# A change to a kernel

A Trainium2 kernel in Tile for eight cores. Each change is traced through the code before it is run; then its result is given, and at the end why.

## The inputs

From the reference program:

~~~python
kernel_name = 'mk_adaln_ffn_d1_seqx_r8_f404a4'
~~~

The reference program's inputs, by name, type and shape, before any split over the cores:

~~~text
x: bfloat16 [128, 32, 512]
cond_128: bfloat16 [128, 128]
fside_S_0: bfloat16 [32]
L0_cond_weight: bfloat16 [32, 8, 9]
L0_cond_c_weight: bfloat16 [32, 128]
L0_ffn_w_gate: bfloat16 [1376, 512]
L0_ffn_w_up: bfloat16 [1376, 512]
L0_ffn_w_down: bfloat16 [512, 1376]
~~~

## The kernel

This version passes the check below.

~~~python
import concourse.bass as bass
import concourse.tile as tile
from concourse import mybir
from concourse.libnrt import PhysicalAddress, get_dma_mask_from_physical
from concourse.replica_groups import logical_to_physical_core_id
BF = mybir.dt.bfloat16
F16 = mybir.dt.float16
F32 = mybir.dt.float32
ALU = mybir.AluOpType
ACTF = mybir.ActivationFunctionType
ET = mybir.EngineType
X = mybir.AxisListType.X
MAGIC = 1536.0
NT = 4
PB = 1280
BLOCKED = (1, 2)
H = 512
INTER = 1376
PADI = 1408
CH = 43
CW = 8 * CH
KT = 11
KA = 6
CORES = ("core_a", "core_b", "hbm")
def input_shard_spec():
    return {
        "x": (CORES, None, None),
        "cond_128": (CORES, None),
        "L0_ffn_w_gate": (CORES, None),
        "L0_ffn_w_up": (CORES, None),
        "L0_ffn_w_down": (CORES, None),
    }
WAVES = [(t, lo, lo + 256) for t in range(3) for lo in (0, 256)]
QUADS = [(t, cb, hb) for t in (3,) for cb in range(2) for hb in range(2)]
NW = 2 + 2 * 4 + len(QUADS)
def kernel(tc, ins, outs):
    nc = tc.nc
    x, cond, fside = ins["x"], ins["cond_128"], ins["fside_S_0"]
    cw, ccw = ins["L0_cond_weight"], ins["L0_cond_c_weight"]
    wg, wu, wd = ins["L0_ffn_w_gate"], ins["L0_ffn_w_up"], ins["L0_ffn_w_down"]
    V, S, P, T = nc.vector, nc.scalar, nc.gpsimd, nc.tensor
    ov = outs[0][:, :, :].rearrange("(r t j) c l -> t (j c) r l", r=8, t=NT)
    with (
        tc.sbuf_pool(name="sb", bufs=1) as sb,
        tc.sbuf_pool(name="work", bufs=2) as wk,
        tc.psum_pool(name="ps", bufs=2) as ps,
    ):
        wl = [sb.tile([128, 8, 2 * 4 * CH], BF, name=f"wl{c}") for c in range(4)]
        wdl = sb.tile([128, 8, 12 * 64], BF, name="wdl")
        rx = [sb.tile([128, 8, hi - lo], BF, name=f"rx{i}") for i, (_, lo, hi) in enumerate(WAVES)]
        rt = [sb.tile([128, 8, 256], BF, name=f"rt{t}{cb}") for t in (3,) for cb in range(2)]
        rq = [rt[cb][64 * hb : 64 * hb + 64] for t, cb, hb in QUADS]
        oq = [sb.tile([128, 128], BF, name=f"oq{t}{cb}{hb}") for t, cb, hb in QUADS]
        with (
            tc.collective(
                replica_groups=[list(range(8))],
                shared_outs=[*[w[:] for w in wl], wdl[:], *[r[:] for r in rx], *[r[:] for r in rt]],
                sems=4 + NW,
            ) as cc,
            tc.manual_schedule(engines={ET.PE, ET.DVE, ET.Activation, ET.SP, ET.Pool}),
        ):
            wraw = sb.tile([86, 4, H], BF, name="wraw")
            x3 = sb.tile([96, 16, 520], BF, name="x3")
            wdraw = sb.tile([64, INTER], BF, name="wdraw")
            xt = sb.tile([128, 3, H], BF, name="xt")
            xg = sb.tile([128, 2, 2, 128], BF, name="xg")
            cwr = sb.tile([32, 8, 9], BF, name="cwr")
            condr = sb.tile([16, 128], BF, name="condr")
            ccr = sb.tile([32, 128], BF, name="ccr")
            biasw = sb.tile([128, 32], BF, name="biasw")
            def load_w(eng, w, a, gu):
                eng.dma_start(wraw[:, 2 * gu + a, :], w[86 * a : 86 * a + 86, :])
            def load_x(eng, t, n0, n1):
                eng.dma_start(
                    x3[32 * t : 32 * t + 32, n0:n1, 4 - t : 516 - t],
                    x[n0:n1, :, :].rearrange("n c l -> c n l"),
                )
            idf = sb.tile([128, 128], F32, name="idf")
            gmask = sb.tile([32, 4], F32, name="gmask")
            dummy = sb.tile([128, 1], F32, name="dummy")
            ones = sb.tile([128, 4], BF, name="ones")
            idb = sb.tile([128, 128], BF, name="idb")
            idh = sb.tile([128, 128], F16, name="idh")
            zer = sb.tile([128, H], BF, name="zer")
            load_w(nc.sync, wg, 0, 0)
            load_w(nc.sync, wu, 0, 1)
            nc.sync.dma_start(cwr[:], cw[:, :, :])
            V.memset(zer[:], 0.0)
            for t in range(3):
                rows = slice(32 * t, 32 * t + 32)
                V.memset(x3[rows, :, 0 : 4 - t], 0.0)
                V.memset(x3[rows, :, 516 - t : 520], 0.0)
            V.memset(dummy[:], 0.0)
            V.memset(biasw[:], 0.0)
            V.memset(ones[:], 1.0)
            load_x(nc.sync, 0, 0, 4)
            load_x(nc.sync, 1, 0, 4)
            load_x(nc.sync, 2, 0, 4)
            for n0, n1 in ((4, 8), (8, 12), (12, 16)):
                for t in range(3):
                    load_x(nc.sync, t, n0, n1)
            S.activation(dummy[:], dummy[:], ACTF.Silu)
            P.memset(gmask[:], 1.0)
            P.memset(idf[:], 0.0)
            P.affine_select(
                out=gmask[:], in_=gmask[:], compare_op=ALU.is_ge, fill=0.0, base=0,
                pattern=[[-8, 4]], channel_multiplier=1,
            )
            P.affine_select(
                out=idf[:], in_=idf[:], compare_op=ALU.not_equal, fill=1.0, base=0,
                pattern=[[-1, 128]], channel_multiplier=1,
            )
            P.affine_select(
                out=gmask[:], in_=gmask[:], compare_op=ALU.is_ge, fill=0.0, base=7,
                pattern=[[8, 4]], channel_multiplier=-1,
            )
            nc.gpsimd.dma_start(condr[:], cond[:, :])
            nc.gpsimd.dma_start(ccr[:], ccw[:, :])
            nc.gpsimd.dma_start(biasw[0:1, :], fside[:].rearrange("(a c) -> a c", a=1))
            V.tensor_copy(idb[:], idf[:])
            V.tensor_copy(idh[:], idf[:])
            wam = sb.tile([86, 2, 2], F32, name="wam")
            wsc = sb.tile([86, 2, 2], F32, name="wsc")
            winv = sb.tile([86, 2, 2], F32, name="winv")
            wq16 = sb.tile([86, 4, H], F16, name="wq16")
            wq = sb.tile([86, 4, H], BF, name="wq")
            mine = sb.tile([128, 4, 2, 4, CH], BF, name="mine")
            def w_max(p, gu, eng=V):
                eng.tensor_reduce(
                    wam[:, p, gu : gu + 1], wraw[:, 2 * gu + p, :], axis=X, op=ALU.max, apply_absolute_value=True
                )
            def w_scale(p):
                V.tensor_scalar(wsc[:, p, :], wam[:, p, :], 1.0 / 127.0, 1e-8, op0=ALU.mult, op1=ALU.max)
                V.reciprocal(winv[:, p, :], wsc[:, p, :])
            def w_round(p, gu, eng):
                a = 2 * gu + p
                if eng is S:
                    S.activation(wq16[:, a, :], wraw[:, a, :], ACTF.Copy, bias=MAGIC, scale=winv[:, p, gu : gu + 1])
                else:
                    eng.tensor_scalar(
                        wq16[:, a, :], wraw[:, a, :], winv[:, p, gu : gu + 1], MAGIC, op0=ALU.mult, op1=ALU.add
                    )
            def w_dequant(p, gu, eng):
                a = 2 * gu + p
                eng.tensor_scalar(
                    wq[:, a, :], wq16[:, a, :], -MAGIC, wsc[:, p, gu : gu + 1], op0=ALU.add, op1=ALU.mult
                )
            pws = {}
            def w_transpose(p, gu):
                a = 2 * gu + p
                pw = ps.tile([128, 4, 86], BF, tag="tp", name="pw")
                for k in range(4):
                    T.transpose(pw[:, k, :], wq[:, a, 128 * k : 128 * k + 128], idb[0:86, 0:86])
                pws[p, gu] = pw
            def w_evac(p, gu, hf, copy):
                copy(mine[:, 2 * p + hf, gu, :, :], pws[p, gu][:, :, CH * hf : CH * hf + CH])
            def w_evac2(p, gu, copy):
                src = pws[p, gu][:].rearrange("p k (hf j) -> p hf k j", hf=2)
                copy(mine[:, 2 * p : 2 * p + 2, gu, :, :], src)
            def w_send(*cs):
                for c in cs:
                    cc.remote_dma_broadcast_einops(
                        wl[c][:], mine[:, c].rearrange("p g k j -> p (g k j)"),
                        remote_sem=cc.sems[c], local_sem=cc.sems[6], repeat="R p f -> S p R f",
                    )
                    cc.wait_inc(cc.sems[c], 16, acquire=[wl[c][:]])
            def w_send0(gu):
                cols = slice(4 * CH * gu, 4 * CH * gu + 4 * CH)
                cc.remote_dma_broadcast_einops(
                    wl[0][:, :, cols], mine[:, 0, gu].rearrange("p k j -> p (k j)"),
                    remote_sem=cc.sems[7 * gu], local_sem=cc.sems[6], repeat="R p f -> S p R f",
                )
                cc.wait_inc(cc.sems[7 * gu], 16, acquire=[wl[0][:, :, cols]])
            def keep_warm(n):
                warm = ps.tile([128, H], F32, tag="u", name="warm")
                for _ in range(n):
                    T.matmul(warm[:], zer[:, 0:128], zer[:], start=True, stop=True)
            w3 = sb.tile([96, 3, 32], BF, name="w3")
            wexp = sb.tile([32, 9, 4, 8], BF, name="wexp")
            ctT = sb.tile([128, 48], BF, name="ctT")
            ctx = sb.tile([128, NT], F32, name="ctx")
            p3s = []
            def conv_weights():
                V.tensor_tensor(
                    wexp[:],
                    cwr[:].rearrange("o c t -> o t c").unsqueeze(2).broadcast_to([32, 9, 4, 8]),
                    gmask[:].unsqueeze(1).unsqueeze(3).broadcast_to([32, 9, 4, 8]),
                    op=ALU.mult,
                )
                p3 = ps.tile([96, 3, 32], BF, tag="dn", name="p3")
                for m in range(3):
                    T.transpose(
                        p3[:, m, :], wexp[:, 3 * m : 3 * m + 3].rearrange("o t g c -> o (t g c)"), idb[0:32, 0:32]
                    )
                S.copy(w3[:], p3[:])
            pcs = []
            def context_t():
                pc = ps.tile([128, 48], BF, tag="tp", name="pc")
                T.transpose(pc[:, 0:16], condr[:], idb[0:16, 0:16])
                T.transpose(pc[:, 16:48], ccr[:], idb[0:32, 0:32])
                pcs.append(pc)
            def context_evac():
                S.copy(ctT[:], pcs[0][:])
            def context():
                pctx = ps.tile([128, NT], F32, tag="u", name="pctx")
                cview = ctT[:, 0:16].rearrange("d (t j) -> d j t", j=4)
                for j in range(4):
                    T.matmul(pctx[32 * j : 32 * j + 32, :], ctT[:, 16:48], cview[:, j, :], start=True, stop=False)
                    T.matmul(pctx[32 * j : 32 * j + 32, :], biasw[:], ones[:], start=False, stop=True)
                S.copy(ctx[:], pctx[:])
            xam = sb.tile([128, NT], F32, name="xam")
            sx = sb.tile([128, NT], F32, name="sx")
            epsx = sb.tile([128, NT], F32, name="epsx")
            xinv = sb.tile([128, NT], F32, name="xinv")
            xqT = [sb.tile([128, 4, 128], BF, name=f"xqT{t}") for t in range(NT)]
            xq = [sb.tile([128, H], F16, name=f"xq{t}") for t in range(NT)]
            xc = [sb.tile([128, H], F32, name=f"xc{t}") for t in range(NT)]
            pcvs, pxs = {}, {}
            def conv(t, lo=0, hi=3):
                if lo == 0:
                    pcvs[t] = ps.tile([128, H], F32, tag=("dn", "dn", "g", "dn")[t], name="pcv")
                pcv = pcvs[t]
                for m in range(lo, hi):
                    for j in range(4):
                        T.matmul(
                            pcv[32 * j : 32 * j + 32, :], w3[:, m, :], x3[:, 4 * t + j, 3 * m : 3 * m + 512],
                            start=(m == 0), stop=(m == 2),
                        )
            def x_bias(t):
                S.activation(xc[t][:], pcvs[t][:], ACTF.Identity, bias=ctx[:, t : t + 1])
            def x_max(t):
                V.tensor_reduce(xam[:, t : t + 1], xc[t][:], axis=X, op=ALU.max, apply_absolute_value=True)
            def x_scale(t):
                c1 = slice(t, t + 1)
                V.tensor_scalar(sx[:, c1], xam[:, c1], 1.0 / 127.0, 1e-8, op0=ALU.mult, op1=ALU.max)
            def x_recip(t):
                V.reciprocal(xinv[:, t : t + 1], sx[:, t : t + 1])
            def x_round(t, eng):
                eng.tensor_scalar(xq[t][:], xc[t][:], xinv[:, t : t + 1], MAGIC, op0=ALU.mult, op1=ALU.add)
            def x_round_half(t, i):
                c = slice(256 * i, 256 * i + 256)
                V.tensor_scalar(xq[t][:, c], xc[t][:, c], xinv[:, t : t + 1], MAGIC, op0=ALU.mult, op1=ALU.add)
            def x_transpose_half(t, i):
                px = ps.tile([128, 2, 128], F16, tag="tp", name="pxh")
                for k in range(2):
                    T.transpose(px[:, k, :], xq[t][:, 128 * (2 * i + k) : 128 * (2 * i + k) + 128], idh[:])
                S.activation(xqT[t][:, 2 * i : 2 * i + 2], px[:], ACTF.Copy, bias=-MAGIC)
            def x_transpose(t):
                px = ps.tile([128, 4, 128], F16, tag="tp", name="px")
                for k in range(4):
                    T.transpose(px[:, k, :], xq[t][:, 128 * k : 128 * k + 128], idh[:])
                pxs[t] = px
            def x_evac(t):
                S.activation(xqT[t][:, 0:2], pxs[t][:, 0:2], ACTF.Copy, bias=-MAGIC)
                S.activation(xqT[t][:, 2:4], pxs[t][:, 2:4], ACTF.Copy, bias=-MAGIC)
            dam = sb.tile([64, 1], F32, name="dam")
            dsc = sb.tile([64, 1], F32, name="dsc")
            dinv = sb.tile([64, 1], F32, name="dinv")
            dq16 = sb.tile([64, INTER], F16, name="dq16")
            dq = sb.tile([64, PADI], BF, name="dq")
            dmine = sb.tile([128, 2, 32, 12], BF, name="dmine")
            dam4 = sb.tile([64, 4], F32, name="dam4")
            def d_max4(i):
                V.tensor_reduce(
                    dam4[:, i : i + 1], wdraw[:, CW * i : CW * i + CW], axis=X, op=ALU.max, apply_absolute_value=True
                )
            def d_max():
                V.tensor_reduce(dam[:], dam4[:], axis=X, op=ALU.max)
            def d_scale():
                V.tensor_scalar(dsc[:], dam[:], 1.0 / 127.0, 1e-8, op0=ALU.mult, op1=ALU.max)
                V.reciprocal(dinv[:], dsc[:])
            def d_quant():
                P.tensor_scalar(dq16[:], wdraw[:], dinv[:], MAGIC, op0=ALU.mult, op1=ALU.add)
                P.tensor_scalar(
                    dq[:, 0:INTER].rearrange("p (c r j) -> p c r j", c=4, r=8),
                    dq16[:].rearrange("p (r c j) -> p c r j", c=4, r=8),
                    -MAGIC, dsc[:], op0=ALU.add, op1=ALU.mult,
                )
            dsum = sb.tile([64, 4], F32, name="dsum")
            djunk = sb.tile([64, INTER], BF, name="djunk")
            def d_sum():
                S.activation(djunk[:], dq[:, 0:INTER], ACTF.Copy, accum_out=dsum[:, 0:1])
            def d_parts():
                for i in range(3):
                    part = dq[:, INTER + i : INTER + i + 1]
                    P.tensor_scalar(part, dsum[:, i : i + 1], -1.0, None, op0=ALU.mult)
                    if i < 2:
                        P.tensor_tensor(dsum[:, i + 1 : i + 2], dsum[:, i : i + 1], part, op=ALU.add)
            tbd = sb.tile([64, 4, 32, 12], BF, name="tbd")
            def d_blocks():
                pairs = tbd[:].bitcast(F32).rearrange("p q j m -> p m q j")
                V.transpose(pairs[:, 0:5], dq[:, 0:PB].bitcast(F32).rearrange("p (m q j) -> p m q j", m=5, q=4))
                V.transpose(tbd[:, 0:3, :, 10], dq[:, PB : PB + 96].rearrange("p (q j) -> p q j", q=3))
            def d_block_last():
                V.transpose(tbd[:, 3, :, 10], dq[:, PB + 96 : PADI])
            def d_spread(copy, lo, hi):
                for i in range(lo, hi):
                    q, b = i // 2, i % 2
                    to = dmine[32 * q : 32 * q + 32, b].rearrange("i j k -> i (j k)")
                    frm = tbd[32 * b : 32 * b + 32, q].rearrange("i j k -> i (j k)")
                    copy(to.bitcast(F32), frm.bitcast(F32))
            def d_send():
                cc.remote_dma_broadcast_einops(
                    wdl[:], dmine[:].rearrange("p b j k -> p (b j k)"), remote_sem=cc.sems[4], local_sem=cc.sems[6], repeat="R p f -> S p R f"
                )
                cc.wait_inc(cc.sems[4], 16, acquire=[wdl[:]])
            h = [sb.tile([128, PADI], F32, name=f"h{t}") for t in range(NT)]
            ham = sb.tile([128, NT, 4], F32, name="ham")
            pus, sgs = {}, {}
            def gu_g(c, t):
                wv = wl[c][:].rearrange("p r (g k j) -> p g k r j", g=2, k=4)
                pg = ps.tile([128, CW], F32, tag="g", name="pg")
                for k in range(4):
                    T.matmul(pg[:], xqT[t][:, k, :], wv[:, 0, k], start=(k == 0), stop=(k == 3))
                sg = wk.tile([128, CW], F32, name="sg")
                sgs[c, t] = (pg, sg)
            def gu_silu(c, t):
                pg, sg = sgs[c, t]
                S.activation(sg[:], pg[:], ACTF.Silu, scale=sx[:, t : t + 1])
            def gu_u(c, t, inside=None):
                wv = wl[c][:].rearrange("p r (g k j) -> p g k r j", g=2, k=4)
                pu = ps.tile([128, CW], F32, tag="u", name="pu")
                for k in range(4):
                    if k == 1 and inside:
                        inside()
                    T.matmul(pu[:], xqT[t][:, k, :], wv[:, 1, k], start=(k == 0), stop=(k == 3))
                pus[c, t] = pu
            def gu_mm(c, t):
                gu_g(c, t)
                gu_silu(c, t)
                gu_u(c, t)
            def gu_mul(c, t):
                V.tensor_tensor(h[t][:, CW * c : CW * c + CW], pus[c, t][:], sgs[c, t][1][:], op=ALU.mult)
            def gu_max(c, t):
                V.tensor_reduce(
                    ham[:, t, c : c + 1], h[t][:, CW * c : CW * c + CW], axis=X, op=ALU.max, apply_absolute_value=True
                )
            def gu(c, t):
                gu_mm(c, t)
                gu_mul(c, t)
                gu_max(c, t)
            hscq = sb.tile([128, 2], F32, name="hscq")
            def spread(t):
                for hb in range(2):
                    rows = slice(64 * hb, 64 * hb + 64)
                    for g in range(2):
                        P.tensor_tensor(
                            hscq[64 * g : 64 * g + 64, hb : hb + 1], hs[rows, t : t + 1], sx[rows, t : t + 1],
                            op=ALU.mult,
                        )
            hm = sb.tile([128, NT], F32, name="hm")
            hpre = sb.tile([128, NT], F32, name="hpre")
            hs = sb.tile([128, NT], F32, name="hs")
            hsc = sb.tile([128, NT], F32, name="hsc")
            hinv = sb.tile([128, NT], F32, name="hinv")
            hq = [wk.tile([128, PADI], F16, name="hq") for t in range(NT)]
            hT = {t: sb.tile([128, KT, 128], BF, name=f"hT{t}") for t in (0, 3)}
            tb = [wk.tile([128, 4, 32, 12], F16, name="tb") for _ in BLOCKED]
            hD = {t: sb.tile([128, 4, 32, 12], F16, name=f"hD{t}") for t in BLOCKED}
            def kcols(ap, k):
                if k == KT - 1:
                    return ap[:, PB:PADI]
                lo = 256 * (k // 2) + k % 2
                return ap[:, lo : lo + 255 : 2]
            def lhs(t, k, b0=0, b1=4):
                if t not in BLOCKED:
                    return hT[t][:, k, 32 * b0 : 32 * b1]
                return hD[t][:].rearrange("p b j k -> p k (b j)")[:, k, 32 * b0 : 32 * b1]
            def h_blocks(t, q0=0, q1=4):
                n = BLOCKED.index(t)
                pairs = tb[n][:].bitcast(F32).rearrange("p q j m -> p m q j")
                frm = hq[t][:, 0:PB].bitcast(F32).rearrange("p (m q j) -> p m q j", m=5, q=4)
                V.transpose(pairs[:, 0:5, q0:q1], frm[:, :, q0:q1])
                V.transpose(tb[n][:, q0:q1, :, 10], hq[t][:, PB + 32 * q0 : PB + 32 * q1].rearrange("p (q j) -> p q j", j=32))
            def h_spread(t, copy, lo, hi):
                n = BLOCKED.index(t)
                for i in range(lo, hi):
                    q, b = i // 4, i % 4
                    to = hD[t][32 * q : 32 * q + 32, b].rearrange("i j k -> i (j k)")
                    frm = tb[n][32 * b : 32 * b + 32, q].rearrange("i j k -> i (j k)")
                    copy(to.bitcast(F32), frm.bitcast(F32))
            def h_max3(t):
                V.tensor_reduce(hm[:, t : t + 1], ham[:, t, 0:3], axis=X, op=ALU.max)
            def h_pre(t):
                c1 = slice(t, t + 1)
                V.tensor_scalar(hpre[:, c1], hm[:, c1], 1.0 / 127.0, epsx[:, c1], op0=ALU.mult, op1=ALU.max)
            def h_scale(t):
                c1 = slice(t, t + 1)
                V.tensor_scalar(hs[:, c1], ham[:, t, 3:4], 1.0 / 127.0, hpre[:, c1], op0=ALU.mult, op1=ALU.max)
                if t == NT - 1:
                    spread(t)
            def h_recip(t):
                V.reciprocal(hinv[:, t : t + 1], hs[:, t : t + 1])
            Q1, Q2 = 768, PADI
            def h_round(t):
                c1 = slice(t, t + 1)
                if t < NT - 1:
                    V.tensor_tensor(hsc[:, c1], hs[:, c1], sx[:, c1], op=ALU.mult)
                if t < 2:
                    half = PADI // 2
                    S.activation(hq[t][:, half:], h[t][:, half:], ACTF.Copy, bias=MAGIC, scale=hinv[:, c1])
                    P.tensor_scalar(hq[t][:, 0:half], h[t][:, 0:half], hinv[:, c1], MAGIC, op0=ALU.mult, op1=ALU.add)
                    return
                if t == 2:
                    S.activation(hq[t][:, 512:], h[t][:, 512:], ACTF.Copy, bias=MAGIC, scale=hinv[:, c1])
                    P.tensor_scalar(
                        hq[t][:, 0:512], h[t][:, 0:512], hinv[:, c1], MAGIC, op0=ALU.mult, op1=ALU.add
                    )
                    return
                S.activation(hq[t][:, Q1:Q2], h[t][:, Q1:Q2], ACTF.Copy, bias=MAGIC, scale=hinv[:, c1])
                for a, b in ((0, 256), (256, Q1)):
                    V.tensor_scalar(hq[t][:, a:b], h[t][:, a:b], hinv[:, c1], MAGIC, op0=ALU.mult, op1=ALU.add)
            pts = {}
            def h_transpose(t):
                tags = ("tp", "tp")
                for i, (lo, hi) in enumerate(((0, KA), (KA, KT))):
                    pt = ps.tile([128, KA, 128], F16, tag=tags[i], name="pt")
                    for k in range(lo, hi):
                        T.transpose(pt[:, k - lo, :], kcols(hq[t], k), idh[:])
                    pts[t, i] = pt
            def h_evac_a(t):
                V.tensor_scalar(hT[t][:, 0:KA, :], pts[t, 0][:], MAGIC, 127.0, op0=ALU.subtract, op1=ALU.min)
            def h_evac_b(t):
                S.activation(hT[t][:, KA:KT, :], pts[t, 1][:, 0 : KT - KA, :], ACTF.Copy, bias=-MAGIC)
            PIECES = ((0, 1), (1, 3), (3, 6), (6, 8), (8, 11))
            def h_transpose_last(t):
                for i, (lo, hi) in enumerate(PIECES):
                    pt = ps.tile([128, hi - lo, 128], F16, tag=("tp", "tp", "u", "u", "g")[i], name="ptl")
                    for k in range(lo, hi):
                        T.transpose(pt[:, k - lo, :], kcols(hq[t], k), idh[:])
                    pts[t, i] = pt
            def h_evac_last(t):
                for i, (lo, hi) in enumerate(PIECES):
                    if i in (2, 4):
                        V.tensor_scalar(hT[t][:, lo:hi, :], pts[t, i][:], MAGIC, 127.0, op0=ALU.subtract, op1=ALU.min)
                    else:
                        S.activation(hT[t][:, lo:hi, :], pts[t, i][:], ACTF.Copy, bias=-MAGIC)
            dv = wdl[:].rearrange("p r (o k) -> p k r o", k=12)
            dns = {}
            def down_mm(w, lo, hi):
                t, base, end = WAVES[w]
                if lo == base:
                    dns[w] = ps.tile([128, end - base], F32, tag="dn", name="dn")
                for k in range(KT):
                    T.matmul(
                        dns[w][:, lo - base : hi - base], lhs(t, k), dv[:, k, lo // 64 : hi // 64, :],
                        start=(k == 0), stop=(k == KT - 1),
                    )
            def down(w):
                t, lo, hi = WAVES[w]
                down_mm(w, lo, hi)
                down_out(w)
            def down_out(w):
                t, lo, hi = WAVES[w]
                dn = dns[w]
                V.scalar_tensor_tensor(
                    rx[w][:, 0, :], dn[:], hsc[:, t : t + 1], xt[:, t, lo:hi], op0=ALU.mult, op1=ALU.add
                )
            def down_q(i):
                t, cb, hb = QUADS[i]
                dn = ps.tile([128, 128], F32, tag=("dn", "g")[i // 2], name="dnq")
                for k in range(KT):
                    for g in range(2):
                        o = 4 * cb + 2 * g
                        T.matmul(
                            dn[64 * g : 64 * g + 64, :], lhs(t, k, 2 * hb, 2 * hb + 2),
                            dv[:, k, o : o + 2, :], start=(k == 0), stop=(k == KT - 1),
                        )
                V.scalar_tensor_tensor(
                    oq[i][:], dn[:], hscq[:, hb : hb + 1], xg[:, cb, hb, :],
                    op0=ALU.mult, op1=ALU.add,
                )
                wave(
                    [(rq[i][:, :, 128 * g : 128 * g + 128], oq[i][64 * g : 64 * g + 64, :]) for g in range(2)],
                    rq[i], ov[t][64 * hb : 64 * hb + 64, :, 256 * cb : 256 * cb + 256],
                )
            def gather(w):
                t, lo, hi = WAVES[w]
                n = 128 if t == 0 else 64
                for p in range(0, 128, n):
                    land = rx[w][p : p + n, :, :]
                    wave([(land, land[:, 0, :])], land, ov[t][p : p + n, :, lo:hi])
            def wsem(w):
                return cc.sems[(0, 7, 1, 5)[w] if w < 4 else 4 + w]
            pending, sent_parts = [], []
            def wave(parts, land, dest):
                pending.append((len(sent_parts), parts, land, dest))
                sent_parts.append(len(parts))
            def flush():
                sent = cc.sems[6]
                last = pending[-1][0] == NW - 1
                for arm in tc.SwitchCoreId([ET.Pool, ET.SP], n=128):
                    rank = arm.logical % 8
                    base = arm.logical - rank
                    for w, parts, land, dest in pending:
                        sem = wsem(w)
                        if rank == 0:
                            if len(parts) > 1:
                                for to, frm in parts:
                                    P.tensor_copy(to[:, 0, :], frm)
                            total = 0
                            for r in range(1, 8):
                                ph = logical_to_physical_core_id(base + r)
                                total += get_dma_mask_from_physical(ph, int(arm)).bit_count()
                            cc.wait_inc(sem, total * len(parts), acquire=[land[:, 1:8, :]])
                            nc.sync.dma_start(dest, land)
                        else:
                            ph = logical_to_physical_core_id(base)
                            dst = PhysicalAddress.from_phys(ph)
                            mask = get_dma_mask_from_physical(int(arm), ph)
                            for to, frm in parts:
                                cc.remote_dma(
                                    to[:, rank, :], frm, remote_sem=sem, local_sem=sent,
                                    pid=dst.pnc, routing_id=dst.rid, dma_engine_mask=mask,
                                )
                    if rank and last:
                        cc.wait_inc(sent, sum(sent_parts) * mask.bit_count(), block_collective=True)
                pending.clear()
            keep_warm(7)
            w_max(0, 0)
            conv_weights()
            keep_warm(1)
            w_max(0, 1)
            w_scale(0)
            w_round(0, 0, V)
            w_round(0, 1, V)
            w_dequant(0, 0, V)
            w_dequant(0, 1, V)
            conv(0, 0, 1)
            context_t()
            context_evac()
            conv(0, 1, 3)
            context()
            x_bias(0)
            w_transpose(0, 0)
            w_evac(0, 0, 0, V.tensor_copy)
            w_send0(0)
            w_transpose(0, 1)
            w_evac(0, 1, 0, V.tensor_copy)
            w_send0(1)
            V.memset(wraw[:, 1:4:2, 0:2], 0.0)
            load_w(nc.sync, wg, 1, 0)
            load_w(nc.sync, wu, 1, 1)
            conv(1)
            x_max(0)
            w_evac(0, 0, 1, V.tensor_copy)
            x_bias(1)
            x_scale(0)
            w_evac(0, 1, 1, V.tensor_copy)
            w_send(1)
            nc.gpsimd.dma_start(wdraw[:], wd[:, :])
            conv(2)
            x_bias(2)
            x_recip(0)
            x_round(0, V)
            V.memset(xt[:, :, 0:2], 0.0)
            nc.sync.dma_start(xt[:], x[0:12, :, :].rearrange("(t j) c l -> (j c) t l", t=3))
            conv(3, 0, 2)
            x_max(1)
            x_transpose_half(0, 0)
            x_transpose_half(0, 1)
            conv(3, 2, 3)
            x_bias(3)
            x_scale(1)
            x_recip(1)
            x_round(1, V)
            x_max(2)
            x_scale(2)
            x_recip(2)
            gu_g(0, 0)
            x_max(3)
            x_round(2, P)
            x_scale(3)
            x_recip(3)
            x_round(3, P)
            x_transpose(1)
            x_evac(1)
            gu_silu(0, 0)
            gu_u(0, 0)
            w_max(1, 0)
            gu_mul(0, 0)
            w_max(1, 1)
            gu_g(0, 1)
            x_transpose(2)
            x_evac(2)
            gu_silu(0, 1)
            gu_u(0, 1)
            gu_max(0, 0)
            w_scale(1)
            gu_mul(0, 1)
            d_max4(0)
            w_round(1, 0, P)
            w_round(1, 1, P)
            w_dequant(1, 0, P)
            w_dequant(1, 1, P)
            V.memset(dq[:, INTER:PADI], 0.0)
            for t in range(NT):
                P.memset(h[t][:, INTER:PADI], 0.0)
            for b in [*tb, tbd]:
                P.memset(b[:, :, :, 11:12], 0.0)
            gu_g(0, 2)
            x_transpose(3)
            x_evac(3)
            gu_silu(0, 2)
            gu_u(0, 2)
            gu_max(0, 1)
            gu_mul(0, 2)
            d_max4(1)
            gu_mm(0, 3)
            gu_max(0, 2)
            gu_mul(0, 3)
            gu_mm(1, 0)
            w_transpose(1, 0)
            w_transpose(1, 1)
            w_evac2(1, 0, V.tensor_copy)
            w_evac2(1, 1, V.tensor_copy)
            w_send(2, 3)
            d_max4(2)
            gu_mul(1, 0)
            d_max4(3)
            d_max()
            d_scale()
            d_quant()
            gu_mm(1, 1)
            gu_mul(1, 1)
            gu_max(0, 3)
            gu_max(1, 0)
            gu_mm(1, 2)
            gu_mul(1, 2)
            gu_max(1, 1)
            V.tensor_scalar(epsx[:], xinv[:], 1e-8, None, op0=ALU.mult)
            gu_mm(1, 3)
            gu_mul(1, 3)
            gu_max(1, 2)
            d_blocks()
            gu_g(2, 0)
            gu_silu(2, 0)
            gu_u(2, 0)
            gu_mul(2, 0)
            d_spread(V.tensor_copy, 0, 2)
            d_sum()
            d_parts()
            d_spread(S.copy, 5, 6)
            d_spread(P.tensor_copy, 2, 5)
            for g in range(2):
                for cb in range(2):
                    lo = 256 * cb + 128 * g
                    nc.sync.dma_start(
                        xg[64 * g : 64 * g + 64, cb],
                        x[12:16, :, lo : lo + 128].rearrange("(h j) c l -> (j c) h l", h=2),
                    )
            gu_max(2, 0)
            gu_mm(3, 0)
            h_max3(0)
            h_pre(0)
            gu_mul(3, 0)
            gu_max(3, 0)
            gu_mm(2, 1)
            d_block_last()
            h_scale(0)
            d_spread(S.copy, 6, 7)
            d_spread(P.tensor_copy, 7, 8)
            d_send()
            h_recip(0)
            h_round(0)
            gu_mul(2, 1)
            gu_max(2, 1)
            gu_mm(3, 1)
            h_max3(1)
            h_pre(1)
            gu_mul(3, 1)
            gu_max(3, 1)
            h_scale(1)
            h_recip(1)
            gu_mm(2, 2)
            h_round(1)
            h_transpose(0)
            h_evac_a(0)
            h_evac_b(0)
            gu_mul(2, 2)
            gu_mm(3, 2)
            h_blocks(1)
            h_spread(1, P.tensor_copy, 0, 8)
            h_spread(1, S.copy, 10, 16)
            gu_mul(3, 2)
            gu_max(2, 2)
            h_max3(2)
            h_pre(2)
            gu_max(3, 2)
            h_scale(2)
            h_recip(2)
            down(0)
            h_round(2)
            gu_max(1, 3)
            cc.wait_inc(cc.sems[6], 6 * nc.gpsimd.remote_dma_broadcast_local_sem_inc, block_collective=True)
            gather(0)
            flush()
            h_spread(1, P.tensor_copy, 8, 10)
            down(1)
            gather(1)
            flush()
            gu_mm(2, 3)
            h_blocks(2, 0, 2)
            h_blocks(2, 2, 4)
            h_spread(2, P.tensor_copy, 0, 4)
            h_spread(2, P.tensor_copy, 8, 11)
            gu_mul(2, 3)
            h_spread(2, V.tensor_copy, 11, 12)
            gu_g(3, 3)
            gu_silu(3, 3)
            gu_u(3, 3)
            h_spread(2, S.copy, 4, 8)
            h_spread(2, S.copy, 12, 16)
            down(2)
            gather(2)
            gu_mul(3, 3)
            gu_max(2, 3)
            down(3)
            gather(3)
            flush()
            h_max3(3)
            gu_max(3, 3)
            h_pre(3)
            h_scale(3)
            h_recip(3)
            down(4)
            gather(4)
            h_round(3)
            down(5)
            gather(5)
            h_transpose_last(3)
            h_evac_last(3)
            for i in range(4):
                down_q(i)
            flush()
~~~

## The check

Each version is built for the chip and then run in the instruction-level simulator with its race detector on. The run must end, and the outputs must be finite and agree with the reference within bounds. A version can fail by a data race, a semaphore race, a deadlock, NaN or inf, wrong values, a read of memory that it has not written, or a refusal by the build. The simulator fills memory that was never written with NaN and refuses most reads of bytes that still belong to an earlier tile. Tile gives a tile its slot at its first write; tiles of one tag take their slots in the order in which the code first writes them, while other ready work may be reordered; a deadlock over slots is found when the kernel is built. The race detector takes semaphore waits and drains, with what follows from them, as order. Queue order serves between TensorE's matmuls and transposes, except in the row-tile case below; on another engine it does not order a compute instruction's write after an earlier compute instruction's read, whatever the distance. It also counts as data races, when nothing orders them, two engines on one PSUM bank and 32-partition quadrant, reads included; two matmuls from different row tiles of one tiling mode into one bank and quadrant; and two Pool instructions in which different Q7 cores both read or both write the same 16 partitions, the cores being counted from each operand's start partition. A wait on an engine's compute instruction covers its earlier compute instructions. Most reads of SBUF or PSUM bytes last written under another tensor's name are refused, padding included.

## Change 1, to the kernel above

~~~diff
--- before.py
+++ after.py
@@ -13,7 +13,7 @@
 MAGIC = 1536.0
 NT = 4
 PB = 1280
-BLOCKED = (1, 2)
+BLOCKED = (0, 1, 2)
 H = 512
 INTER = 1376
 PADI = 1408
@@ -354,7 +354,7 @@
             hsc = sb.tile([128, NT], F32, name="hsc")
             hinv = sb.tile([128, NT], F32, name="hinv")
             hq = [wk.tile([128, PADI], F16, name="hq") for t in range(NT)]
-            hT = {t: sb.tile([128, KT, 128], BF, name=f"hT{t}") for t in (0, 3)}
+            hT = {t: sb.tile([128, KT, 128], BF, name=f"hT{t}") for t in (3,)}
             tb = [wk.tile([128, 4, 32, 12], F16, name="tb") for _ in BLOCKED]
             hD = {t: sb.tile([128, 4, 32, 12], F16, name=f"hD{t}") for t in BLOCKED}
             def kcols(ap, k):
@@ -402,9 +402,9 @@
                     P.tensor_scalar(hq[t][:, 0:half], h[t][:, 0:half], hinv[:, c1], MAGIC, op0=ALU.mult, op1=ALU.add)
                     return
                 if t == 2:
-                    S.activation(hq[t][:, 512:], h[t][:, 512:], ACTF.Copy, bias=MAGIC, scale=hinv[:, c1])
-                    P.tensor_scalar(
-                        hq[t][:, 0:512], h[t][:, 0:512], hinv[:, c1], MAGIC, op0=ALU.mult, op1=ALU.add
+                    S.activation(hq[t][:, 704:], h[t][:, 704:], ACTF.Copy, bias=MAGIC, scale=hinv[:, c1])
+                    V.tensor_scalar(
+                        hq[t][:, 0:704], h[t][:, 0:704], hinv[:, c1], MAGIC, op0=ALU.mult, op1=ALU.add
                     )
                     return
                 S.activation(hq[t][:, Q1:Q2], h[t][:, Q1:Q2], ACTF.Copy, bias=MAGIC, scale=hinv[:, c1])
@@ -669,52 +669,58 @@
             h_max3(1)
             h_pre(1)
             gu_mul(3, 1)
+            h_blocks(0)
+            h_spread(0, S.copy, 0, 2)
+            h_spread(0, P.tensor_copy, 2, 5)
             gu_max(3, 1)
             h_scale(1)
             h_recip(1)
             gu_mm(2, 2)
+            gu_mm(3, 2)
             h_round(1)
-            h_transpose(0)
-            h_evac_a(0)
-            h_evac_b(0)
             gu_mul(2, 2)
-            gu_mm(3, 2)
+            gu_mul(3, 2)
+            h_spread(0, P.tensor_copy, 5, 9)
+            h_spread(0, S.copy, 9, 13)
+            h_spread(0, V.tensor_copy, 13, 16)
+            gu_g(2, 3)
+            gu_silu(2, 3)
+            gu_u(2, 3)
             h_blocks(1)
-            h_spread(1, P.tensor_copy, 0, 8)
-            h_spread(1, S.copy, 10, 16)
-            gu_mul(3, 2)
             gu_max(2, 2)
+            gu_mul(2, 3)
+            h_spread(1, P.tensor_copy, 0, 6)
+            gu_max(3, 2)
             h_max3(2)
             h_pre(2)
-            gu_max(3, 2)
             h_scale(2)
             h_recip(2)
+            gu_g(3, 3)
+            gu_silu(3, 3)
+            gu_u(3, 3)
+            h_spread(1, S.copy, 10, 16)
             down(0)
             h_round(2)
-            gu_max(1, 3)
             cc.wait_inc(cc.sems[6], 6 * nc.gpsimd.remote_dma_broadcast_local_sem_inc, block_collective=True)
             gather(0)
             flush()
-            h_spread(1, P.tensor_copy, 8, 10)
+            h_spread(1, P.tensor_copy, 6, 8)
+            gu_mul(3, 3)
+            h_spread(1, V.tensor_copy, 8, 10)
             down(1)
             gather(1)
             flush()
-            gu_mm(2, 3)
             h_blocks(2, 0, 2)
             h_blocks(2, 2, 4)
             h_spread(2, P.tensor_copy, 0, 4)
             h_spread(2, P.tensor_copy, 8, 11)
-            gu_mul(2, 3)
             h_spread(2, V.tensor_copy, 11, 12)
-            gu_g(3, 3)
-            gu_silu(3, 3)
-            gu_u(3, 3)
             h_spread(2, S.copy, 4, 8)
             h_spread(2, S.copy, 12, 16)
+            gu_max(2, 3)
             down(2)
             gather(2)
-            gu_mul(3, 3)
-            gu_max(2, 3)
+            gu_max(1, 3)
             down(3)
             gather(3)
             flush()
~~~

### Trace

1. The hunks in order.
 - `BLOCKED = (0, 1, 2)`: three entries; `tb` and `hD` each grow from two tiles to three, and `BLOCKED.index(t)` shifts to 0, 1, 2.
 - `hT` keeps only tile 3; `hT0` goes.
 - `h_round(2)`: the split moves from 512 to 704, and the low part moves from Pool to Vector.
 - Main sequence: `h_transpose(0)`, `h_evac_a(0)` and `h_evac_b(0)` are removed (tag `tp`, two slots). `h_blocks(0)` and five `h_spread(0, ...)` calls are added. The `gu` work for (3,2), (2,3) and (3,3) moves earlier (tags `g`, `u`, `sg`). The pieces of `h_spread(1, ...)` are reassigned. `gu_max(1, 3)` and `gu_max(2, 3)` move.

2. Space. `hT0` was 11*128*2 = 2816 bytes per partition; the new `hD0` is 4*32*12*2 = 3072 bytes. The growth is 256 bytes, and `tb` stays in a pool declared `tc.sbuf_pool(name="work", bufs=2)`, so no sum is needed.

3. Which slots do the three `tb` tiles get? The line is `tb = [wk.tile([128, 4, 32, 12], F16, name="tb") for _ in BLOCKED]`, and all three tiles carry the name `tb`. Elsewhere, in the `bufs=1` pool, members of one list get separate names (`f"rx{i}"`, `f"wl{c}"`) and live together, so the name separates the tags. Equal names in `wk` therefore share one tag with two slots, just as `hq` shares two slots among four tiles. Before the change, two tiles met two slots exactly. Now there are three tiles for two slots.

4. When is each `tb` tile first written? The unchanged loop `for b in [*tb, tbd]:` issues `P.memset(b[:, :, :, 11:12], 0.0)`, right after the `h` padding memsets and before `gu_g(0, 2)`.
 - Trip 0 writes `tb[0]` and takes slot 0.
 - Trip 1 writes `tb[1]` and takes slot 1.
 - Trip 2 writes `tb[2]` and needs a third slot, so it must wait for `tb[0]` to be released.
 - Trip 3 would write `tbd`, which is in `sb` and has its own bytes.

5. What releases `tb[0]`? A release depends on every accessor of the tile. The accessors of `tb[0]` are that memset, the two Vector transposes in `h_blocks(0)`, and the sixteen copies of `h_spread(0, ...)`: Activation 0-1, Pool 2-4, Pool 5-8, Activation 9-12, Vector 13-15. All of the latter are written far later than the memset. The Pool copies are issued by `h_spread(0, P.tensor_copy, 2, 5)` and `h_spread(0, P.tensor_copy, 5, 9)`, on the same Pool queue as the memset of `tb[2]`.

6. Can the Pool memset be passed by those later copies? The section is opened with `tc.manual_schedule(engines={ET.PE, ET.DVE, ET.Activation, ET.SP, ET.Pool})`, which names every engine, Pool included. Read plainly, the written order on Pool is kept. Then the memset of `tb[2]` stands in front of `P.tensor_copy` 2-4 and 5-8. The memset waits for the copies, and the copies stand behind the memset. A cycle results.

7. Is there a second path to the same cycle, apart from the Pool copies? `h_blocks(0)` reads `hq[0]`, whose low half is written on Pool by `h_round(0)`: `P.tensor_scalar(hq[t][:, 0:half], ...)`. That too is written after the memset. Even `d_quant()`, on Pool, lies behind it. So `tb[0]` cannot reach its last reader while Pool is held at the memset, and spreading only on Activation and Vector would not have helped. `tb[1]` fares no better, since its readers are later still.

8. Does `hq` have the same trouble? Its four tiles share two slots, but each first write is in `h_round`. `hq[2]` is written in `h_round(2)`, after `h_blocks(0)`, which is now the only reader of `hq[0]`. `hq[3]` is written in `h_round(3)`, after `h_blocks(1)`. Both releases precede the need on Vector.

9. PSUM and `sg` slots in the moved `gu` work. The order of `u` is now pu(2,2), pu(3,2), pu(2,3), pu(3,3), two slots. pu(2,3) needs `gu_mul(2, 2)` and pu(3,3) needs `gu_mul(3, 2)`; both precede on Vector. `sg` for (2,3) needs `gu_mul(2, 2)`, and for (3,3) `gu_mul(3, 2)`. `g` tiles are released by their silu calls. These close.

10. Is every block of the stationary operands written? `hD[0]`: 0-1, 2-4, 5-8, 9-12, 13-15 gives all sixteen before `down(0)`. `hD[1]`: 0-5, 10-15, 6-7, 8-9 gives all sixteen before `down(1)`. Column 11 of each `tb` would come from the memset loop, so the 12-wide copies read written bytes, if it ever finished.

11. Values for tile 0 without `bias=-MAGIC`. `hD[0]` holds 1536 plus the rounded value, and the down weights carry the negated row sum in three padding columns through `d_parts`, while padded `h` columns of zero round to 1536. The offset therefore cancels as for tiles 1 and 2. `gu_max(2, 3)` and `gu_max(1, 3)` still precede `h_max3(3)`, and `gu_max(3, 2)` precedes `h_scale(2)`. The Vector `h_round(2)` uses SBUF operands only, a legal form already used in `h_round(3)`.

12. Weighing. The slots, coverage and values of the moved work hold. The one fault is the third `tb` tile: its first write on Pool waits for a release that needs later Pool work in a hand-ordered queue. It depends on no timing and would be met while the kernel is built. The only escape would be a scheduler that moves the memset behind the copies, which the manual schedule on Pool speaks against. The forecast is a deadlock over slots.

Verdict before the run: it deadlocks (chance of passing: 6 in 100).

### Result

The version deadlocked.

~~~text
concourse.bass_interp.DeadlockException: Deadlock detected!
Tile tb_233 (needed by I-438, InstMemset from kernel.py::600) is waiting for a slot of tag 'tb' (without tag= or offset=, a tile's tag is its name) of pool 'work' (bufs=2); all of that tag's slots are held by tb_231, tb_232.
If the tiles on a line above must be live at the same time, raise bufs= for their tag or give some of them another tag.
Core 0, ins I-439, InstMemset from kernel.py::600 deadlocked waiting for instruction I-438, InstMemset from kernel.py::600 to start in instruction I-439
Core 0, ins I-500, InstRemoteDMABroadcastHostgenTriggerAnt from kernel.py::162 deadlocked waiting for instruction I-439, InstMemset from kernel.py::600 to start in instruction I-500
Core 0, ins I-501, InstRemoteWaitInc from kernel.py::166 deadlocked waiting for instruction I-500, InstRemoteDMABroadcastHostgenTriggerAnt from kernel.py::162 to complete in instruction I-501
Core 0, ins I-502, InstRemoteDMABroadcastHostgenTriggerAnt from kernel.py::162 deadlocked waiting for instruction I-501, InstRemoteWaitInc from kernel.py::166 to start in instruction I-502
Core 0, ins I-503, InstRemoteWaitInc from kernel.py::166 deadlocked waiting for instruction I-502, InstRemoteDMABroadcastHostgenTriggerAnt from kernel.py::162 to complete in instruction I-503
Core 0, ins I-510, InstTensorScalarPtr from kernel.py::273 deadlocked waiting for instruction I-503, InstRemoteWaitInc from kernel.py::166 to start in instruction I-510
Core 0, ins I-511, InstTensorScalarPtr from kernel.py::274 deadlocked waiting for instruction I-510, InstTensorScalarPtr from kernel.py::273 to complete in instruction I-511
Core 0, ins I-556, InstStreamTranspose from kernel.py::292 deadlocked waiting for instruction I-511, InstTensorScalarPtr from kernel.py::274 to complete in instruction I-556
[cut]
~~~

## Trying a fix

Steps 3 to 6 found this fault: `tb_233`, needed by memset I-438, is `tb[2]`, while `tb_231` and `tb_232` hold both slots of tag `tb`. A repair can supply a third home; separate names in `sb` give one without doubling each tag under `bufs=2`.

~~~diff
--- before.py
+++ after.py
@@ -356,5 +356,5 @@
             hq = [wk.tile([128, PADI], F16, name="hq") for t in range(NT)]
             hT = {t: sb.tile([128, KT, 128], BF, name=f"hT{t}") for t in (3,)}
-            tb = [wk.tile([128, 4, 32, 12], F16, name="tb") for _ in BLOCKED]
+            tb = [sb.tile([128, 4, 32, 12], F16, name=f"tb{t}") for t in BLOCKED]
             hD = {t: sb.tile([128, 4, 32, 12], F16, name=f"hD{t}") for t in BLOCKED}
             def kcols(ap, k):
~~~

Three names in the `bufs=1` pool give three tags, so no memset waits for a release. The staging takes 9216 bytes per partition instead of 6144; all the printed SBUF tiles together come to roughly 192,000 bytes, below about 208 KiB. The remaining risk is a fault behind the deadlock in the moved `hq`, `sg` or `u` work, but each release there is written before its need. A pass is likely. Chance of passing: 88 in 100.

The patched version passed the check.

The run confirms that with a tag per tile the build no longer stops and the moved work passes the check; the patched version was not run on a chip. It proves neither the byte total nor any hunk alone. The patch cures the fault and keeps the whole change, giving up 3072 bytes per partition. Another place to mend is `h_blocks` and `h_spread`: two tiles indexed modulo two would reuse `tb[0]` for tile 2; that version was not run.

## Why change 1 failed

The rule that decides the case is that a tile without `tag=` or `offset=` takes its name as its tag, and that a tag, unless `bufs=` is raised for it, has only the slots that its pool's `bufs` gives. The message states it; the cycle on the Pool queue comes from the code. Before the change `BLOCKED` had two entries, so each staging tile kept a slot of its own and neither initialising memset had to wait for a release.

On a chip. The build stops while the instructions are being ordered, so no program exists and nothing reaches a chip.

The trace in hindsight. Steps 3 to 6 decided it, and the message bears them out.

Step 6 rested on reading `manual_schedule` as keeping Pool's written order; the message's chain, in which later Pool instructions wait for earlier ones to start, supports that. The findings of steps 9 to 11 about slots, block coverage and values fit the patched version, which keeps those lines and passed.

To carry over. When a list that sizes a comprehension of same-named pool tiles grows, count the tiles against `bufs` and find each one's first write; an early initialising write of the extra tile on a hand-ordered queue cannot wait for a reader written later on that queue, nor for a reader on another engine that needs later work of that queue.
